# A change to a kernel

A Trainium2 kernel in Tile. Each change is traced through the code before it is run; then its result is given, and at the end why.

## The inputs

From the reference program:

~~~python
kernel_name = 'mk_conv_attn_hybrid_d2_conv_nchw384_d136e6'
~~~

The reference program's inputs, by name, type and shape:

~~~text
x: float32 [4, 384, 32, 32]
L0_conv_x_proj_weight: float32 [4, 44, 384]
L0_conv_dt_projs_weight: float32 [4, 384, 12]
L0_conv_dt_projs_bias: float32 [4, 384]
L0_conv_A_logs: float32 [1536, 16]
L0_conv_Ds: float32 [1536]
L0_conv_ln_weight: float32 [384]
L0_conv_ln_bias: float32 [384]
L1_attn_Wq: float32 [384, 384]
L1_attn_Wk: float32 [384, 384]
L1_attn_Wv: float32 [384, 384]
L1_ffn_gate_w: float32 [384, 4]
L1_ffn_gate_b: float32 [4]
L1_ffn_w1: float32 [4, 384, 1536]
L1_ffn_b1: float32 [4, 1536]
L1_ffn_w2: float32 [4, 1536, 384]
L1_ffn_b2: float32 [4, 384]
~~~

## The kernel

This version passes the check below.

~~~python
from contextlib import ExitStack
import concourse.bass as bass
import concourse.tile as tile
from concourse import mybir
from concourse.masks import make_identity
from concourse._compat import with_exitstack
F32 = mybir.dt.float32
AF = mybir.ActivationFunctionType
ALU = mybir.AluOpType
AX = mybir.AxisListType
PSUM = bass.MemoryType.PSUM
DRAM = bass.MemoryType.DRAM
P = 128
B = 4
C = 384
M = C // P
HW = 32
L = HW * HW
NH = L // 512
K = 4
N = 16
R = 12
E = 4
HID = 4 * C
NF = HID // P
BC0 = 32
XD = BC0 + 2 * N
NEG = -1.0e30
DJ = 32
NI = P // DJ
NQ = N // NI
NJ = P // DJ
NG = C // DJ
PAIRS = ((0, 2), (1, 3))
@with_exitstack
def hybrid_kernel(
    ctx: ExitStack,
    tc: tile.TileContext,
    x: bass.AP,
    w_x: bass.AP,
    w_dt: bass.AP,
    dt_bias: bass.AP,
    a_logs: bass.AP,
    d_skip: bass.AP,
    ln_w: bass.AP,
    ln_b: bass.AP,
    wq: bass.AP,
    wk: bass.AP,
    wv: bass.AP,
    gate_w: bass.AP,
    gate_b: bass.AP,
    w1: bass.AP,
    b1: bass.AP,
    w2: bass.AP,
    b2: bass.AP,
    group: bass.AP,
    out: bass.AP,
):
    nc = tc.nc
    const = ctx.enter_context(tc.tile_pool(name="const", bufs=1))
    dram = ctx.enter_context(tc.tile_pool(name="dram", bufs=1, space=DRAM))
    ident = const.tile([P, P], F32, tag="ident", name="ident")
    make_identity(nc, ident)
    mean_w = const.tile([P, P], F32, tag="mean_w", name="mean_w")
    nc.vector.memset(mean_w, 1.0 / C)
    eps = const.tile([P, 1], F32, tag="eps", name="eps")
    nc.vector.memset(eps, 1e-5)
    x1 = [dram.tile([P, M, L], F32, tag=f"x1_{b}", name=f"x1_{b}") for b in range(B)]
    def layernorm(psum, tmp, dst, src, name):
        mu = psum.tile([P, 512], F32, tag="pm", name=f"mu_{name}")
        for c in range(M):
            nc.tensor.matmul(mu, mean_w, src[:, c, :], start=(c == 0), stop=(c == M - 1))
        nc.vector.tensor_tensor(
            dst, src, mu.unsqueeze(1).to_broadcast([P, M, 512]), ALU.subtract
        )
        sq = tmp.tile([P, M, 512], F32, tag="ln_sq", name=f"sq_{name}")
        nc.scalar.activation(sq, dst, AF.Square)
        var = psum.tile([P, 512], F32, tag="pm", name=f"var_{name}")
        for c in range(M):
            nc.tensor.matmul(var, mean_w, sq[:, c, :], start=(c == 0), stop=(c == M - 1))
        rstd = tmp.tile([P, 512], F32, tag="ln_rstd", name=f"rstd_{name}")
        nc.scalar.activation(rstd, var, AF.Sqrt, bias=eps)
        nc.vector.reciprocal(rstd, rstd)
        nc.vector.tensor_tensor(
            dst, dst, rstd.unsqueeze(1).to_broadcast([P, M, 512]), ALU.mult
        )
    with ExitStack() as ph:
        wts = ph.enter_context(tc.tile_pool(name="s_w", bufs=1))
        one = ph.enter_context(tc.tile_pool(name="s_one", bufs=1))
        two = ph.enter_context(tc.tile_pool(name="s_two", bufs=2))
        bcp = ph.enter_context(tc.tile_pool(name="s_bc", bufs=3))
        dtp = ph.enter_context(tc.tile_pool(name="s_dt", bufs=6))
        hp = ph.enter_context(tc.tile_pool(name="s_h", bufs=4))
        scr = ph.enter_context(tc.tile_pool(name="s_scr", bufs=4, space=DRAM))
        ps_y = ph.enter_context(tc.tile_pool(name="s_psy", bufs=1, space=PSUM))
        ps_b = ph.enter_context(tc.tile_pool(name="s_psb", bufs=2, space=PSUM))
        ps_m = ph.enter_context(tc.tile_pool(name="s_psm", bufs=2, space=PSUM))
        def load_x(b):
            xn = one.tile([P, M, L], F32, tag="xn", name=f"xn_{b}")
            nc.sync.dma_start(xn, x[b].rearrange("(m p) l -> p m l", p=P))
            return xn
        first_x = load_x(0)
        grp = wts.tile([P, M, C], F32, tag="grp", name="grp")
        nc.scalar.dma_start(grp, group.rearrange("(c p) d -> p c d", p=P))
        wx = wts.tile([P, M, K, XD], F32, tag="wx", name="wx")
        nc.scalar.dma_start(wx, w_x.rearrange("(c p) k j -> p c k j", p=P))
        wdt = wts.tile([R, K, C], F32, tag="wdt", name="wdt")
        nc.scalar.dma_start(wdt, w_dt)
        dtb = wts.tile([P, K, M], F32, tag="dtb", name="dtb")
        nc.scalar.dma_start(dtb, dt_bias)
        lnw = wts.tile([P, M], F32, tag="lnw", name="lnw")
        nc.scalar.dma_start(lnw, ln_w)
        lnb = wts.tile([P, M], F32, tag="lnb", name="lnb")
        nc.scalar.dma_start(lnb, ln_b)
        dsk = wts.tile([P, M, K], F32, tag="dsk", name="dsk")
        nc.scalar.dma_start(dsk, d_skip)
        dsum = wts.tile([P, M], F32, tag="dsum", name="dsum")
        nc.vector.tensor_reduce(dsum, dsk, AX.X, ALU.add)
        a_raw = wts.tile([P, K * NG, N], F32, tag="a_raw", name="a_raw")
        for i in range(NI):
            nc.scalar.dma_start(
                a_raw[i * DJ : (i + 1) * DJ], a_logs.rearrange("(g d) n -> d g n", d=DJ)
            )
        a4 = wts.tile([P, K * NG, NQ], F32, tag="a4", name="a4")
        for i in range(NI):
            s = slice(i * DJ, (i + 1) * DJ)
            nc.vector.tensor_copy(
                a4[s], a_raw[s].rearrange("p g (q i) -> p g q i", i=NI)[:, :, :, i]
            )
        nc.scalar.activation(a4, a4, AF.Exp)
        nc.vector.tensor_scalar_mul(a4, a4, -1.0)
        sel = wts.tile([P, DJ], F32, tag="sel", name="sel")
        nc.vector.tensor_reduce(sel, ident.rearrange("p (i d) -> p d i", d=DJ), AX.X, ALU.add)
        def groupnorm(b, xn):
            st = two.tile([P, M, NH, 6], F32, tag="gn_st", name=f"gn_st_{b}")
            mv = two.tile([P, M, 2], F32, tag="gn_mv", name=f"gn_mv_{b}")
            for m in range(M):
                for h in range(NH):
                    nc.vector.bn_stats(st[:, m, h, :], xn[:, m, h * 512 : (h + 1) * 512])
                nc.vector.bn_aggr(mv[:, m, :], st[:, m].rearrange("p h s -> p (h s)"))
            def over_group(v, name):
                ps = ps_m.tile([P, 512], F32, tag="pm", name=f"gn_{name}_{b}")
                for m in range(M):
                    for c in range(M):
                        nc.tensor.matmul(
                            ps[:, m : m + 1],
                            grp[:, c, m * P : (m + 1) * P],
                            v[:, c : c + 1],
                            start=(c == 0),
                            stop=(c == M - 1),
                        )
                return ps[:, :M]
            mean_c = two.tile([P, M], F32, tag="gn_mc", name=f"gn_mc_{b}")
            nc.vector.tensor_copy(mean_c, mv[:, :, 0])
            mean = two.tile([P, M], F32, tag="gn_mean", name=f"gn_mean_{b}")
            nc.vector.tensor_copy(mean, over_group(mean_c, "mean"))
            dev = two.tile([P, M], F32, tag="gn_dev", name=f"gn_dev_{b}")
            nc.vector.tensor_sub(dev, mean_c, mean)
            nc.vector.tensor_mul(dev, dev, dev)
            nc.vector.tensor_add(dev, dev, mv[:, :, 1])
            rstd = two.tile([P, M], F32, tag="gn_rstd", name=f"gn_rstd_{b}")
            nc.scalar.activation(rstd, over_group(dev, "var"), AF.Sqrt, bias=eps)
            nc.vector.reciprocal(rstd, rstd)
            xt = one.tile([P, M, L], F32, tag="xt", name=f"xt_{b}")
            for m in range(M):
                nc.vector.tensor_scalar(
                    xn[:, m, :], xn[:, m, :], mean[:, m : m + 1], rstd[:, m : m + 1],
                    ALU.subtract, ALU.mult,
                )
                nc.scalar.copy(
                    xt[:, m, :].rearrange("p (w h) -> p w h", h=HW),
                    xn[:, m, :].rearrange("p (h w) -> p w h", w=HW),
                )
            return xt
        pend = {}
        def project_x(b, k):
            u = state[b][0] if k % 2 == 0 else state[b][1]
            xd = two.tile([XD, L], F32, tag=f"xd{k // 2}", name=f"xd_{b}_{k}")
            for h in range(NH):
                s = bass.ts(h, 512)
                ps = ps_m.tile([P, 512], F32, tag="pm", name=f"pxd_{b}_{k}_{h}")
                for c in range(M):
                    nc.tensor.matmul(
                        ps[:XD, :], wx[:, c, k, :], u[:, c, s], start=(c == 0), stop=(c == M - 1)
                    )
                nc.scalar.copy(xd[:, s], ps[:XD, :])
            rows = scr.tile([2, N, L], F32, tag="rows", name=f"rows_{b}_{k}")
            nc.sync.dma_start(rows.rearrange("j n l -> (j n) l"), xd[BC0:XD, :])
            dts = scr.tile([2, C, L], F32, tag="dts", name=f"dts_{b}_{k}")
            pend[b, k] = (u, xd, rows, dts)
        def project_dt(b, k, m):
            u, xd, rows, dts = pend[b, k]
            dt = two.tile([P, 2, L], F32, tag="dt", name=f"dt_{b}_{k}_{m}")
            for h in range(NH):
                s = bass.ts(h, 512)
                ps = ps_m.tile([P, 512], F32, tag="pm", name=f"pdt_{b}_{k}_{m}_{h}")
                nc.tensor.matmul(
                    ps, wdt[:, k, m * P : (m + 1) * P], xd[:R, s], start=True, stop=True
                )
                nc.scalar.activation(dt[:, 0, s], ps, AF.Softplus, bias=dtb[:, k, m : m + 1])
            nc.vector.tensor_mul(dt[:, 1, :], dt[:, 0, :], u[:, m, :])
            nc.scalar.dma_start(
                dts[:, m * P : (m + 1) * P, :].rearrange("j p l -> p j l"), dt
            )
        def spread_dt(b, k, g):
            dts = pend[b, k][3]
            out_ = []
            for j, tag in enumerate(("dt4", "du4")):
                t = dtp.tile([P, L], F32, tag=tag, name=f"{tag}_{b}_{k}_{g}")
                src = dts[j, g * DJ : (g + 1) * DJ, :]
                src = bass.AP(tensor=src.tensor, offset=src.offset, ap=[[0, NI], *src.ap])
                nc.sync.dma_start(t, src)
                out_.append(t)
            return out_
        def spread_bc(b, k, m, q):
            rows = pend[b, k][2]
            bc = bcp.tile([P, 2, L], F32, tag="bc", name=f"bc_{b}_{k}_{m}_{q}")
            for j in range(2):
                src = rows[j, q * NI : (q + 1) * NI, :]
                src = bass.AP(
                    tensor=src.tensor, offset=src.offset, ap=[src.ap[0], [0, DJ], src.ap[1]]
                )
                nc.sync.dma_start(bc[:, j, :], src)
            return bc
        def unit(b, k, m, q, j, dt4, du4, bc, y, first, last):
            g = m * NJ + j
            step = -1 if k >= 2 else 1
            name = f"{b}_{k}_{g}_{q}"
            da = two.tile([P, L], F32, tag="da", name=f"da_{name}")
            nc.scalar.activation(da, dt4, AF.Exp, scale=a4[:, k * NG + g, q : q + 1])
            v = ps_b.tile([P, L], F32, tag="v", name=f"v_{name}")
            nc.vector.tensor_tensor(v, du4, bc[:, 0, :], ALU.mult)
            h = hp.tile([P, L], F32, tag="h", name=f"h_{name}")
            nc.vector.tensor_tensor_scan(
                h[:, ::step], da[:, ::step], v[:, ::step], 0.0, op0=ALU.mult, op1=ALU.add
            )
            nc.gpsimd.tensor_tensor(h, h, bc[:, 1, :], ALU.mult)
            for half in range(NH):
                s = bass.ts(half, 512)
                nc.tensor.matmul(
                    y[j * DJ : (j + 1) * DJ, s], sel, h[:, s], start=first, stop=last,
                    tile_position=(0, j * DJ),
                )
        state = {}
        def ready_image(b):
            xn = first_x if b == 0 else load_x(b)
            state[b] = (xn, groupnorm(b, xn))
        def finish(b, yb, xr):
            for h in range(NH):
                s = bass.ts(h, 512)
                layernorm(ps_m, one, yb[:, :, s], yb[:, :, s], f"l0_{b}_{h}")
            for m in range(M):
                nc.scalar.activation(
                    yb[:, m, :], yb[:, m, :], AF.Gelu,
                    bias=lnb[:, m : m + 1], scale=lnw[:, m : m + 1],
                )
                nc.vector.tensor_add(xr[:, m, :], xr[:, m, :], yb[:, m, :])
            nc.scalar.dma_start(x1[b], xr)
        def preparation(b, pair):
            todo = []
            if pair == 0:
                todo.append(lambda: ready_image(b))
            ks = PAIRS[pair]
            for k in ks:
                todo.append(lambda k=k: project_x(b, k))
            for m in range(M):
                for k in ks:
                    todo.append(lambda k=k, m=m: project_dt(b, k, m))
            return todo
        stages = [(b, pair) for b in range(B) for pair in range(2)]
        todo = []
        for f in preparation(*stages[0]):
            f()
        yb = {}
        xr = {}
        for si, (b, pair) in enumerate(stages):
            if si + 1 < len(stages):
                todo.extend(preparation(*stages[si + 1]))
            count = 0
            for m in range(M):
                y = ps_y.tile([P, L], F32, tag="y", name=f"y_{b}_{pair}_{m}")
                for k in PAIRS[pair]:
                    dt4 = [spread_dt(b, k, m * NJ + j) for j in range(NJ)]
                    for q in range(NQ):
                        bc = spread_bc(b, k, m, q)
                        for j in range(NJ):
                            unit(
                                b, k, m, q, j, *dt4[j], bc, y,
                                k == PAIRS[pair][0] and q == 0, k == PAIRS[pair][1] and q == NQ - 1,
                            )
                            count += 1
                            if count % 8 == 4 and todo:
                                todo.pop(0)()
                if pair == 0:
                    if m == 0:
                        yb[b] = one.tile([P, M, L], F32, tag="yb", name=f"yb_{b}")
                        xr[b] = one.tile([P, M, L], F32, tag="xr", name=f"xr_{b}")
                        nc.scalar.dma_start(xr[b], x[b].rearrange("(m p) l -> p m l", p=P))
                    nc.vector.scalar_tensor_tensor(
                        yb[b][:, m, :], state[b][0][:, m, :], dsum[:, m : m + 1], y,
                        ALU.mult, ALU.add,
                    )
                else:
                    v = yb[b][:, m, :].rearrange("p (h w) -> p h w", w=HW)
                    nc.vector.tensor_tensor(
                        v, v, y.rearrange("p (w h) -> p h w", h=HW), ALU.add
                    )
            if pair == 1:
                todo.insert(0, lambda b=b: finish(b, yb[b], xr[b]))
        for f in todo:
            f()
    keep = ctx.enter_context(tc.tile_pool(name="keep", bufs=1))
    t2 = keep.tile([P, M, B * L], F32, tag="t2", name="t2")
    with ExitStack() as ph:
        wts = ph.enter_context(tc.tile_pool(name="a_w", bufs=1))
        one = ph.enter_context(tc.tile_pool(name="a_one", bufs=1))
        two = ph.enter_context(tc.tile_pool(name="a_two", bufs=2))
        small = ph.enter_context(tc.tile_pool(name="a_small", bufs=4))
        ps_m = ph.enter_context(tc.tile_pool(name="a_psm", bufs=2, space=PSUM))
        ps_s = ph.enter_context(tc.tile_pool(name="a_pss", bufs=2, space=PSUM))
        ps_t = ph.enter_context(tc.tile_pool(name="a_pst", bufs=1, space=PSUM))
        ps_o = ph.enter_context(tc.tile_pool(name="a_pso", bufs=1, space=PSUM))
        wqkv = wts.tile([P, 3, M, C], F32, tag="wqkv", name="wqkv")
        for j, src in enumerate((wq, wk, wv)):
            nc.scalar.dma_start(wqkv[:, j], src.rearrange("(c p) d -> p c d", p=P))
        causal = wts.tile([P, P], F32, tag="causal", name="causal")
        nc.gpsimd.memset(causal, 0.0)
        nc.gpsimd.affine_select(
            out=causal, in_=causal, compare_op=ALU.is_ge, fill=NEG, base=0,
            pattern=[[-1, P]], channel_multiplier=1,
        )
        scale = float(C) ** -0.5
        def load_t(b):
            xb = two.tile([P, M, L], F32, tag="xb", name=f"xb_{b}")
            nc.sync.dma_start(xb, x1[b])
            return xb
        nxt = load_t(0)
        for b in range(B):
            xb = nxt
            if b + 1 < B:
                nxt = load_t(b + 1)
            xn = one.tile([P, M, L], F32, tag="axn", name=f"axn_{b}")
            for h in range(NH):
                s = bass.ts(h, 512)
                layernorm(ps_m, two, xn[:, :, s], xb[:, :, s], f"at_{b}_{h}")
            qt = one.tile([P, M, L], F32, tag="qt", name=f"qt_{b}")
            kt = one.tile([P, M, L], F32, tag="kt", name=f"kt_{b}")
            for j, dst in ((0, qt), (1, kt)):
                for m in range(M):
                    for h in range(NH):
                        s = bass.ts(h, 512)
                        ps = ps_m.tile([P, 512], F32, tag="pm", name=f"pqk_{b}_{j}_{m}_{h}")
                        for c in range(M):
                            nc.tensor.matmul(
                                ps, wqkv[:, j, c, m * P : (m + 1) * P], xn[:, c, s],
                                start=(c == 0), stop=(c == M - 1),
                            )
                        if j == 0:
                            nc.scalar.copy(dst[:, m, s], ps)
                        else:
                            nc.vector.tensor_copy(dst[:, m, s], ps)
            vt = one.tile([P, L // P, C], F32, tag="vt", name=f"vt_{b}")
            for i in range(L // P):
                ps = ps_m.tile([P, 512], F32, tag="pm", name=f"pv_{b}_{i}")
                for c in range(M):
                    nc.tensor.matmul(
                        ps[:, :C], xn[:, c, i * P : (i + 1) * P], wqkv[:, 2, c, :],
                        start=(c == 0), stop=(c == M - 1),
                    )
                nc.vector.tensor_copy(vt[:, i, :], ps[:, :C])
            for h in range(NH):
                pt = two.tile([P, L // P, 512], F32, tag="pt", name=f"pt_{b}_{h}")
                for q in range(4):
                    i = 4 * h + q
                    wd = (i + 1) * P
                    ss = ps_s.tile([P, L], F32, tag="ss", name=f"ss_{b}_{i}")
                    for o in range(0, wd, 512):
                        e = min(wd, o + 512)
                        for c in range(M):
                            nc.tensor.matmul(
                                ss[:, o:e], qt[:, c, i * P : (i + 1) * P], kt[:, c, o:e],
                                start=(c == 0), stop=(c == M - 1),
                            )
                    nc.vector.tensor_add(ss[:, i * P : wd], ss[:, i * P : wd], causal)
                    nb = small.tile([P, 1], F32, tag="nb", name=f"nb_{b}_{i}")
                    nc.vector.tensor_reduce(nb, ss[:, :wd], AX.X, ALU.max)
                    nc.vector.tensor_scalar_mul(nb, nb, -scale)
                    pr = two.tile([P, L], F32, tag="pr", name=f"pr_{b}_{i}")
                    rs = small.tile([P, 1], F32, tag="rs", name=f"rs_{b}_{i}")
                    nc.scalar.activation(
                        pr[:, :wd], ss[:, :wd], AF.Exp, bias=nb, scale=scale, accum_out=rs
                    )
                    nc.vector.reciprocal(rs, rs)
                    nc.vector.tensor_scalar_mul(pr[:, :wd], pr[:, :wd], rs)
                    for j0 in range(0, i + 1, 4):
                        nj = min(4, i + 1 - j0)
                        tp = ps_t.tile([P, 4, P], F32, tag="tp", name=f"tp_{b}_{i}_{j0}")
                        for j in range(nj):
                            nc.tensor.transpose(
                                tp[:, j, :], pr[:, (j0 + j) * P : (j0 + j + 1) * P], ident
                            )
                        nc.any.tensor_copy(
                            pt[:, j0 : j0 + nj, q * P : (q + 1) * P], tp[:, :nj, :]
                        )
                nj = 4 * h + 4
                for m in range(M):
                    po = ps_o.tile([P, 512], F32, tag="po", name=f"po_{b}_{h}_{m}")
                    for j in range(nj):
                        o = max(0, j - 4 * h) * P
                        nc.tensor.matmul(
                            po[:, o:], vt[:, j, m * P : (m + 1) * P], pt[:, j, o:],
                            start=(j == 0), stop=(j == nj - 1),
                        )
                    nc.vector.tensor_add(
                        t2[:, m, b * L + h * 512 : b * L + (h + 1) * 512],
                        xb[:, m, h * 512 : (h + 1) * 512], po,
                    )
    with ExitStack() as ph:
        one = ph.enter_context(tc.tile_pool(name="f_one", bufs=1))
        two = ph.enter_context(tc.tile_pool(name="f_two", bufs=2))
        wp = ph.enter_context(tc.tile_pool(name="f_w", bufs=2))
        hid = ph.enter_context(tc.tile_pool(name="f_h", bufs=4))
        ps_m = ph.enter_context(tc.tile_pool(name="f_psm", bufs=1, space=PSUM))
        ps_h = ph.enter_context(tc.tile_pool(name="f_psh", bufs=3, space=PSUM))
        ps_o = ph.enter_context(tc.tile_pool(name="f_pso", bufs=4, space=PSUM))
        gw = one.tile([P, M, E], F32, tag="gw", name="gw")
        nc.scalar.dma_start(gw, gate_w.rearrange("(c p) e -> p c e", p=P))
        gb = one.tile([P, E], F32, tag="gb", name="gb")
        nc.scalar.dma_start(gb, gate_b.partition_broadcast(P))
        b1s = one.tile([P, E, NF], F32, tag="b1s", name="b1s")
        nc.scalar.dma_start(b1s, b1)
        b2s = one.tile([P, E, M], F32, tag="b2s", name="b2s")
        nc.scalar.dma_start(b2s, b2)
        def load_expert(e):
            w1s = wp.tile([P, M, HID], F32, tag="w1s", name=f"w1s_{e}")
            nc.sync.dma_start(w1s, w1[e].rearrange("(c p) f -> p c f", p=P))
            w2s = wp.tile([P, NF, C], F32, tag="w2s", name=f"w2s_{e}")
            nc.sync.dma_start(w2s, w2[e].rearrange("(f p) d -> p f d", p=P))
            return w1s, w2s
        weights = {0: load_expert(0), 1: load_expert(1)}
        NT = B * L
        NC = NT // 512
        NTT = NT // P
        xn = one.tile([P, M, NT], F32, tag="fxn", name="fxn")
        sc = one.tile([P, NTT, E], F32, tag="sc", name="sc")
        for h in range(NC):
            s = bass.ts(h, 512)
            layernorm(ps_m, two, xn[:, :, s], t2[:, :, s], f"ff_{h}")
            pg = ps_h.tile([P, 512], F32, tag="ph", name=f"pg_{h}")
            for q in range(4):
                i = 4 * h + q
                for c in range(M):
                    nc.tensor.matmul(
                        pg[:, q * E : (q + 1) * E], xn[:, c, i * P : (i + 1) * P], gw[:, c, :],
                        start=(c == 0), stop=(c == M - 1),
                    )
            nc.vector.tensor_tensor(
                sc[:, 4 * h : 4 * h + 4, :],
                pg[:, : 4 * E].rearrange("p (q e) -> p q e", e=E),
                gb.unsqueeze(1).to_broadcast([P, 4, E]),
                ALU.add,
            )
        def spread(v):
            return v.unsqueeze(2).to_broadcast([P, NTT, E])
        red = one.tile([P, NTT], F32, tag="red", name="red")
        nc.vector.tensor_reduce(red, sc, AX.X, ALU.max)
        nc.vector.tensor_tensor(sc, sc, spread(red), ALU.subtract)
        nc.scalar.activation(sc, sc, AF.Exp)
        nc.vector.tensor_reduce(red, sc, AX.X, ALU.add)
        nc.vector.reciprocal(red, red)
        nc.vector.tensor_tensor(sc, sc, spread(red), ALU.mult)
        cnt = one.tile([P, NTT, E], F32, tag="cnt", name="cnt")
        cmp = one.tile([P, NTT, E], F32, tag="cmp", name="cmp")
        nc.vector.memset(cnt, 0.0)
        for d in range(E):
            other = sc[:, :, d : d + 1]
            if d > 0:
                nc.vector.tensor_tensor(
                    cmp[:, :, :d], other.to_broadcast([P, NTT, d]), sc[:, :, :d], ALU.is_gt
                )
                nc.vector.tensor_add(cnt[:, :, :d], cnt[:, :, :d], cmp[:, :, :d])
            if d < E - 1:
                nc.vector.tensor_tensor(
                    cmp[:, :, d + 1 :], other.to_broadcast([P, NTT, E - 1 - d]),
                    sc[:, :, d + 1 :], ALU.is_ge,
                )
                nc.vector.tensor_add(cnt[:, :, d + 1 :], cnt[:, :, d + 1 :], cmp[:, :, d + 1 :])
        mk = one.tile([P, NTT, E], F32, tag="mk", name="mk")
        nc.vector.scalar_tensor_tensor(mk, cnt, 1.5, sc, ALU.is_lt, ALU.mult)
        nc.vector.tensor_reduce(red, mk, AX.X, ALU.add)
        nc.vector.tensor_scalar_add(red, red, 1e-9)
        nc.vector.reciprocal(red, red)
        nc.vector.tensor_tensor(mk, mk, spread(red), ALU.mult)
        acc = {}
        def hidden(e, h, f):
            ph_ = ps_h.tile([P, 512], F32, tag="ph", name=f"ph_{e}_{h}_{f}")
            w1s = weights[e][0]
            for c in range(M):
                nc.tensor.matmul(
                    ph_, w1s[:, c, f * P : (f + 1) * P], xn[:, c, h * 512 : (h + 1) * 512],
                    start=(c == 0), stop=(c == M - 1),
                )
            ht = hid.tile([P, 512], F32, tag="ht", name=f"ht_{e}_{h}_{f}")
            nc.scalar.activation(ht, ph_, AF.Gelu, bias=b1s[:, e, f : f + 1])
            return ht
        def project(e, h, f, ht):
            w2s = weights[e][1]
            s = bass.ts(h, 512)
            if f == 0:
                acc["y"] = [
                    ps_o.tile([P, 512], F32, tag="po", name=f"fy_{e}_{h}_{m}") for m in range(M)
                ]
                pw = ps_m.tile([P, 512], F32, tag="pm", name=f"pw_{e}_{h}")
                for q in range(4):
                    nc.tensor.matmul(
                        pw[:, q * P : (q + 1) * P],
                        mk[:, 4 * h + q, e : e + 1].to_broadcast([P, P]), ident,
                        start=True, stop=True,
                    )
                acc["w"] = two.tile([P, 512], F32, tag="tw", name=f"tw_{e}_{h}")
                nc.vector.tensor_copy(acc["w"], pw)
            for m in range(M):
                nc.tensor.matmul(
                    acc["y"][m], w2s[:, f, m * P : (m + 1) * P], ht,
                    start=(f == 0), stop=(f == NF - 1),
                )
            if f == NF - 1:
                for m in range(M):
                    tmp = two.tile([P, 512], F32, tag="fo", name=f"fo_{e}_{h}_{m}")
                    nc.vector.scalar_tensor_tensor(
                        tmp, acc["y"][m], b2s[:, e, m : m + 1], acc["w"], ALU.add, ALU.mult
                    )
                    nc.gpsimd.tensor_tensor(t2[:, m, s], t2[:, m, s], tmp, ALU.add)
                if e == E - 1:
                    b, o = h // NH, (h % NH) * 512
                    nc.sync.dma_start(
                        out[b, :, o : o + 512].rearrange("(m p) l -> p m l", p=P), t2[:, :, s]
                    )
                if h == NC - 1 and e + 2 < E:
                    weights[e + 2] = load_expert(e + 2)
        pending = None
        for e in range(E):
            for h in range(NC):
                for f in range(NF):
                    ht = hidden(e, h, f)
                    if pending is not None:
                        project(*pending)
                    pending = (e, h, f, ht)
        project(*pending)
def kernel(**inputs):
    import numpy as np
    import concourse.bacc as bacc
    from concourse.bass_utils import run_bass_kernel_spmd
    g = {n: np.asarray(v) for n, v in inputs.items()}
    f32 = np.float32
    def tiled(v):
        v = v.reshape(*v.shape[:-1], -1, P)
        return np.moveaxis(v, -1, 0)
    wx = np.zeros((C, K, XD), f32)
    proj = np.transpose(g["L0_conv_x_proj_weight"], (2, 0, 1))
    wx[:, :, :R] = proj[:, :, :R]
    wx[:, :, BC0:] = proj[:, :, R:]
    channel = np.arange(C) // (C // 32)
    group = np.where(channel[:, None] == channel[None, :], f32(32.0 / C), f32(0.0)).astype(f32)
    arrays = {
        "x": g["x"].reshape(B, C, L),
        "w_x": wx,
        "w_dt": np.transpose(g["L0_conv_dt_projs_weight"], (2, 0, 1)),
        "dt_bias": tiled(g["L0_conv_dt_projs_bias"]),
        "a_logs": g["L0_conv_A_logs"],
        "d_skip": np.transpose(tiled(g["L0_conv_Ds"].reshape(K, C)), (0, 2, 1)),
        "ln_w": tiled(g["L0_conv_ln_weight"]),
        "ln_b": tiled(g["L0_conv_ln_bias"]),
        "wq": g["L1_attn_Wq"],
        "wk": g["L1_attn_Wk"],
        "wv": g["L1_attn_Wv"],
        "gate_w": g["L1_ffn_gate_w"],
        "gate_b": g["L1_ffn_gate_b"],
        "w1": g["L1_ffn_w1"],
        "b1": tiled(g["L1_ffn_b1"]),
        "w2": g["L1_ffn_w2"],
        "b2": tiled(g["L1_ffn_b2"]),
        "group": group,
    }
    nc = bacc.Bacc("TRN2", target_bir_lowering=False, num_devices=1)
    in_map, args = {}, []
    for name, a in arrays.items():
        a = np.ascontiguousarray(a)
        in_map[f"in_{name}"] = a
        args.append(
            nc.dram_tensor(f"in_{name}", a.shape, mybir.dt.from_np(a.dtype), kind="ExternalInput").ap()
        )
    args.append(nc.dram_tensor("out_0", (B, C, L), F32, kind="ExternalOutput").ap())
    with tile.TileContext(nc) as tc:
        hybrid_kernel(tc, *args)
    r = run_bass_kernel_spmd(nc, [in_map], core_ids=[0])
    return r.results[0]["out_0"].reshape(B, C, HW, HW)
~~~

## The check

Each version is built for the chip and then run in the instruction-level simulator with its race detector on. The run must end, and the outputs must be finite and agree with the reference within bounds. A version can fail by a data race, a semaphore race, a deadlock, NaN or inf, wrong values, a read of memory that it has not written, or a refusal by the build. The simulator fills memory that was never written with NaN and refuses most reads of bytes that still belong to an earlier tile. Tile gives a tile its slot at its first write; tiles of one tag take their slots in the order in which the code first writes them, while other ready work may be reordered; a deadlock over slots is found when the kernel is built.

## Change 1, to the kernel above

~~~diff
--- before.py
+++ after.py
@@ -91,6 +91,7 @@
         bcp = ph.enter_context(tc.tile_pool(name="s_bc", bufs=3))
         dtp = ph.enter_context(tc.tile_pool(name="s_dt", bufs=6))
         hp = ph.enter_context(tc.tile_pool(name="s_h", bufs=4))
+        dap = ph.enter_context(tc.tile_pool(name="s_da", bufs=3))
         scr = ph.enter_context(tc.tile_pool(name="s_scr", bufs=4, space=DRAM))
         ps_y = ph.enter_context(tc.tile_pool(name="s_psy", bufs=1, space=PSUM))
         ps_b = ph.enter_context(tc.tile_pool(name="s_psb", bufs=2, space=PSUM))
@@ -116,21 +117,24 @@
         nc.scalar.dma_start(dsk, d_skip)
         dsum = wts.tile([P, M], F32, tag="dsum", name="dsum")
         nc.vector.tensor_reduce(dsum, dsk, AX.X, ALU.add)
-        a_raw = wts.tile([P, K * NG, N], F32, tag="a_raw", name="a_raw")
+        a_raw = one.tile([P, K * NG, N], F32, tag="xt", name="a_raw")
         for i in range(NI):
-            nc.scalar.dma_start(
-                a_raw[i * DJ : (i + 1) * DJ], a_logs.rearrange("(g d) n -> d g n", d=DJ)
+            nc.scalar.dma_start(a_raw[i::NI], a_logs.rearrange("(g d) n -> d g n", d=DJ))
+        nc.scalar.activation(a_raw, a_raw, AF.Exp)
+        state_i = wts.tile([P, NI], F32, tag="state_i", name="state_i")
+        nc.vector.tensor_reduce(
+            state_i, ident.rearrange("p (d i) -> p i d", i=NI), AX.X, ALU.add
+        )
+        nc.vector.tensor_scalar_mul(state_i, state_i, -1.0)
+        a4 = wts.tile([P, K * NG, NQ], F32, tag="a4", name="a4")
+        nc.vector.memset(a4, 0.0)
+        for i in range(NI):
+            nc.vector.scalar_tensor_tensor(
+                a4, a_raw.rearrange("p g (q i) -> p g q i", i=NI)[:, :, :, i],
+                state_i[:, i : i + 1], a4, ALU.mult, ALU.add,
             )
-        a4 = wts.tile([P, K * NG, NQ], F32, tag="a4", name="a4")
-        for i in range(NI):
-            s = slice(i * DJ, (i + 1) * DJ)
-            nc.vector.tensor_copy(
-                a4[s], a_raw[s].rearrange("p g (q i) -> p g q i", i=NI)[:, :, :, i]
-            )
-        nc.scalar.activation(a4, a4, AF.Exp)
-        nc.vector.tensor_scalar_mul(a4, a4, -1.0)
         sel = wts.tile([P, DJ], F32, tag="sel", name="sel")
-        nc.vector.tensor_reduce(sel, ident.rearrange("p (i d) -> p d i", d=DJ), AX.X, ALU.add)
+        nc.vector.tensor_reduce(sel, ident.rearrange("p (d i) -> p d i", i=NI), AX.X, ALU.add)
         def groupnorm(b, xn):
             st = two.tile([P, M, NH, 6], F32, tag="gn_st", name=f"gn_st_{b}")
             mv = two.tile([P, M, 2], F32, tag="gn_mv", name=f"gn_mv_{b}")
@@ -208,7 +212,7 @@
             for j, tag in enumerate(("dt4", "du4")):
                 t = dtp.tile([P, L], F32, tag=tag, name=f"{tag}_{b}_{k}_{g}")
                 src = dts[j, g * DJ : (g + 1) * DJ, :]
-                src = bass.AP(tensor=src.tensor, offset=src.offset, ap=[[0, NI], *src.ap])
+                src = bass.AP(tensor=src.tensor, offset=src.offset, ap=[src.ap[0], [0, NI], src.ap[1]])
                 nc.sync.dma_start(t, src)
                 out_.append(t)
             return out_
@@ -217,30 +221,49 @@
             bc = bcp.tile([P, 2, L], F32, tag="bc", name=f"bc_{b}_{k}_{m}_{q}")
             for j in range(2):
                 src = rows[j, q * NI : (q + 1) * NI, :]
-                src = bass.AP(
-                    tensor=src.tensor, offset=src.offset, ap=[src.ap[0], [0, DJ], src.ap[1]]
-                )
+                src = bass.AP(tensor=src.tensor, offset=src.offset, ap=[[0, DJ], *src.ap])
                 nc.sync.dma_start(bc[:, j, :], src)
             return bc
-        def unit(b, k, m, q, j, dt4, du4, bc, y, first, last):
+        def front(t):
+            b, k, m, q, j = t["at"]
             g = m * NJ + j
-            step = -1 if k >= 2 else 1
-            name = f"{b}_{k}_{g}_{q}"
-            da = two.tile([P, L], F32, tag="da", name=f"da_{name}")
-            nc.scalar.activation(da, dt4, AF.Exp, scale=a4[:, k * NG + g, q : q + 1])
-            v = ps_b.tile([P, L], F32, tag="v", name=f"v_{name}")
-            nc.vector.tensor_tensor(v, du4, bc[:, 0, :], ALU.mult)
-            h = hp.tile([P, L], F32, tag="h", name=f"h_{name}")
+            name = t["name"] = f"{b}_{k}_{g}_{q}"
+            t["da"] = dap.tile([P, L], F32, tag="da", name=f"da_{name}")
+            nc.scalar.activation(t["da"], t["dt4"], AF.Exp, scale=a4[:, k * NG + g, q : q + 1])
+            t["v"] = ps_b.tile([P, L], F32, tag="v", name=f"v_{name}")
+            return nc.vector.tensor_tensor(t["v"], t["du4"], t["bc"][:, 0, :], ALU.mult)
+        def middle(t):
+            step = -1 if t["at"][1] >= 2 else 1
+            t["h"] = hp.tile([P, L], F32, tag="h", name=f"h_{t['name']}")
             nc.vector.tensor_tensor_scan(
-                h[:, ::step], da[:, ::step], v[:, ::step], 0.0, op0=ALU.mult, op1=ALU.add
+                t["h"][:, ::step], t["da"][:, ::step], t["v"][:, ::step], 0.0,
+                op0=ALU.mult, op1=ALU.add,
             )
-            nc.gpsimd.tensor_tensor(h, h, bc[:, 1, :], ALU.mult)
+        def back(t, after):
+            h, j = t["h"], t["at"][4]
+            product = nc.gpsimd.tensor_tensor(h, h, t["bc"][:, 1, :], ALU.mult)
+            if after is not None:
+                tc.add_manual_dep(
+                    product.ins, after.ins.name,
+                    mybir.DependencyInfo(mybir.DependencyClass.Sync, mybir.DependencyReason.DATA),
+                    reason="beside a scan",
+                )
             for half in range(NH):
                 s = bass.ts(half, 512)
                 nc.tensor.matmul(
-                    y[j * DJ : (j + 1) * DJ, s], sel, h[:, s], start=first, stop=last,
-                    tile_position=(0, j * DJ),
-                )
+                    t["y"][j * DJ : (j + 1) * DJ, s], sel, h[:, s],
+                    start=t["first"], stop=t["last"], tile_position=(0, j * DJ),
+                )
+            if t["then"] is not None:
+                t["then"]()
+        flow = []
+        def push(t):
+            flow.append(t)
+            done = front(t) if t is not None else None
+            if len(flow) > 2 and flow[-3] is not None:
+                back(flow[-3], done)
+            if len(flow) > 1 and flow[-2] is not None:
+                middle(flow[-2])
         state = {}
         def ready_image(b):
             xn = first_x if b == 0 else load_x(b)
@@ -277,6 +300,20 @@
             if si + 1 < len(stages):
                 todo.extend(preparation(*stages[si + 1]))
             count = 0
+            def evict(b=b, pair=pair, m=0, y=None):
+                if pair == 0:
+                    nc.vector.scalar_tensor_tensor(
+                        yb[b][:, m, :], state[b][0][:, m, :], dsum[:, m : m + 1], y,
+                        ALU.mult, ALU.add,
+                    )
+                    return
+                v = yb[b][:, m, :].rearrange("p (h w) -> p h w", w=HW)
+                nc.vector.tensor_tensor(v, v, y.rearrange("p (w h) -> p h w", h=HW), ALU.add)
+                if m == M - 1:
+                    todo.insert(0, lambda: finish(b, yb[b], xr[b]))
+            if pair == 0:
+                yb[b] = one.tile([P, M, L], F32, tag="yb", name=f"yb_{b}")
+                xr[b] = one.tile([P, M, L], F32, tag="xr", name=f"xr_{b}")
             for m in range(M):
                 y = ps_y.tile([P, L], F32, tag="y", name=f"y_{b}_{pair}_{m}")
                 for k in PAIRS[pair]:
@@ -284,29 +321,20 @@
                     for q in range(NQ):
                         bc = spread_bc(b, k, m, q)
                         for j in range(NJ):
-                            unit(
-                                b, k, m, q, j, *dt4[j], bc, y,
-                                k == PAIRS[pair][0] and q == 0, k == PAIRS[pair][1] and q == NQ - 1,
-                            )
+                            last = k == PAIRS[pair][1] and q == NQ - 1
+                            push(dict(
+                                at=(b, k, m, q, j), dt4=dt4[j][0], du4=dt4[j][1], bc=bc, y=y,
+                                first=k == PAIRS[pair][0] and q == 0, last=last,
+                                then=(lambda m=m, y=y, f=evict: f(m=m, y=y))
+                                if last and j == NJ - 1 else None,
+                            ))
                             count += 1
                             if count % 8 == 4 and todo:
                                 todo.pop(0)()
-                if pair == 0:
-                    if m == 0:
-                        yb[b] = one.tile([P, M, L], F32, tag="yb", name=f"yb_{b}")
-                        xr[b] = one.tile([P, M, L], F32, tag="xr", name=f"xr_{b}")
-                        nc.scalar.dma_start(xr[b], x[b].rearrange("(m p) l -> p m l", p=P))
-                    nc.vector.scalar_tensor_tensor(
-                        yb[b][:, m, :], state[b][0][:, m, :], dsum[:, m : m + 1], y,
-                        ALU.mult, ALU.add,
-                    )
-                else:
-                    v = yb[b][:, m, :].rearrange("p (h w) -> p h w", w=HW)
-                    nc.vector.tensor_tensor(
-                        v, v, y.rearrange("p (w h) -> p h w", h=HW), ALU.add
-                    )
-            if pair == 1:
-                todo.insert(0, lambda b=b: finish(b, yb[b], xr[b]))
+            if pair == 0:
+                nc.scalar.dma_start(xr[b], x[b].rearrange("(m p) l -> p m l", p=P))
+        push(None)
+        push(None)
         for f in todo:
             f()
     keep = ctx.enter_context(tc.tile_pool(name="keep", bufs=1))
~~~

### Trace

1. Hunks in the diff's order.
- New SBUF pool `s_da`, bufs=3, for tag "da", which leaves `two`.
- `a_raw` moves to pool `one`, tag "xt". Its DMAs write partitions `i::NI`. `state_i` is new, `a4` is built by masked sums, and `sel` has a new pattern.
- `spread_dt` and `spread_bc` swap their zero-step dims.
- `unit` becomes `front`, `middle`, `back` and `push`, with a manual dependency from v to product.
- The drain of `y` becomes `evict`, called from `back`. `yb`/`xr` tiles are named at stage start, the `xr` DMA follows the m loop, `finish` is queued by `evict`, and two `push(None)` calls end the phase.

2. Partition layout. Before, p = i*32 + d; now it should be p = 4*d + i, with DJ=32 and NI=4.
- `spread_dt` has ap [[L,32],[0,4],[1,L]], so partition 4d+i gets channel d.
- `spread_bc` has [[0,32],[L,4],[1,L]], so partition 4d+i gets row 4q+i. Both are 128 x 1024 elements. The two AP forms have traded places, and the counts match `t` and `bc[:, j, :]`.
- `sel` reduces "p (d i) -> p d i" over i: sel[p,d]=1 where p//4==d. For p=5, d=1 and i=1.
- The matmul output partition j*32+d is channel m*128+32j+d, as `evict` needs. The layouts agree.

3. `a4`. `a_logs` is 1536 x 16, and its view is [32,48,16]. `a_raw[i::NI]` is partitions i, i+4, ..., i+124: 32 of them, so shape [32,48,16].
- Is a partition step of 4 legal? The one-row step rule in the Trainium skill's SBUF page binds compute engines. These are DMAs, and the step sits in dim 0, where its DMA page says the partition is taken from.
- Together i=0..3 cover all 128 partitions before `nc.scalar.activation(a_raw, a_raw, AF.Exp)`, so nothing unwritten is read.
- `state_i` is [P,4], 1 where p%4==i, then negated.
- `a4` starts at 0.0 and receives (exp * state_i) + a4 four times. Three addends are zero and one is -exp(A[4q+i]). Inputs [P,48,4] and [P,48,4] match, all in SBUF at partition 0, and the scalar is [P,1]. The in-place in1 matches the output element for element.
- The index `k * NG + g`, with row k*384+32g+d, is unchanged.

4. Slot of tag "xt", bufs=1. `a_raw` is first written in setup; `xt_0` is first written in `groupnorm(0)`, which `preparation(*stages[0])` calls later. The last reader of `a_raw` is the fourth `scalar_tensor_tensor`, traced earlier and dependent on nothing from groupnorm. The slot is 12288 B against 3072 B needed. No cycle.

5. SBUF per partition, in bytes, rounding small tiles to 32.
- const: 512+512+32 = 1056.
- wts: 4608+3072+6144+768+128 plus 64+32+32+64+32+32 = 14976.
- one: 4*12288+6144+2048 = 57344.
- two: 2*(4096+4096+8192+160+5*32) = 33408.
- bc: 3*8192 = 24576. dt4/du4: 12*4096 = 49152. h: 16384. da: 12288.
- The sum is 209184. The Trainium skill's SBUF page gives about 208 KiB, so about 3,600 B remain. PSUM stays 2+4+2 = 8 banks.

6. Push by hand.
- Push 0: front(0).
- Push 1: front(1), middle(0).
- Push 2: front(2), back(0), middle(1).
- Push n: front(n), back(n-2), middle(n-1).
- v has 2 slots. v_2 needs v_0 free, and scan 0 was traced in push 1. Live are v_n and v_{n-1}.
- da has 3 slots with at most two live. h has 4; h_4 needs h_0, whose matmuls came in push 2.
- Each name `t["h"]`, `t["v"]`, `t["da"]` is set one push before its reader.

7. bc lifetime. One bc serves 4 units, and its last product comes two pushes later, after the next bc is loaded. Three slots: at most two are live in trace order. dt4/du4 are read only by `front`, so at a new k all old ones have their readers traced; six slots serve four new tiles. Holding references in `flow` adds no accessor.

8. Could the manual edge close a loop? product(n-2) waits for the v multiply of n.
- That multiply needs the v slot (scan n-2), du4 and bc_n. The bc slot needs products of three q back, at least nine units earlier.
- Those products wait on multiplies at least seven units back, so the chain descends.
- The `after` instruction is traced before the product. If the edge were read the other way, v_n would wait for product(n-2), which needs only scan(n-2) and its bc. That also descends. Data edges remain Tile's own.

9. y, bufs=1. Let L be the last unit of an m.
- Push L+2 runs back(L), then `t["then"]()`, which reads y.
- Push L+3 runs back(L+1), the first matmul into the next y.
- So the drain is traced before the next tile's first write. `start` remains on k=PAIRS[pair][0], q=0 per j; each j is its own 32-partition quadrant and each half its own bank, so no group clears another's bits.

10. Closures. `then` binds m, y and f=evict; `evict` binds b and pair by default. The inner `lambda: finish(b, yb[b], xr[b])` takes evict's own b. A late call in stage si+1 keeps stage si's values.

11. Late evict against the todo list. For (b,0), m=2, evict falls at push count 2 of stage (b,1). `ready_image(b+1)` pops at count 4, so the xn reader precedes the reload. For (b,1), m=2, evict falls at count 2 of (b+1,0) and inserts finish(b) at index 0, popped at count 4. The stage has 96 units and 12 pops, against at most 9 preparation items plus finish. All preparation is done before its stage.

12. yb and xr, one slot each. `yb[b+1]` is named at stage start while `yb[b]` is still live. Does that steal the slot? The slot is taken at first write, which is evict m=0 at count 34; finish(b) was traced at count 4. `xr[b+1]` is first written by the DMA after the m loop, also after finish(b), and is read only in finish(b+1).

13. The end. `push(None)` stands outside the stage loop. The first runs back(N-1) and middle(N), the second back(N) with `done` None, then evict, which queues finish(3). `for f in todo` runs it. Every unit gets all three parts, and x1[3] is written.

14. Engines. v is written by Vector into PSUM as fp32 and read by Vector's scan as the only PSUM tensor. The product runs on GpSimd with SBUF only. `evict` uses one PSUM input. All are legal by the Trainium skill's PSUM page.

15. Weighing. No fault was found. The riskiest new access is the late `evict` against the single-slot y and yb; it closes on `back` calling `then` before the next unit's first matmul. Smaller residual risks are the stepped partition slice in the DMA and the builder's acceptance of the manual Sync edge. The forecast is a pass.

Verdict before the run: it passes the check (chance of passing: 87 in 100).

### Result

The version passed the check.

## Why change 1 passed

A near version read memory that it had not written, or went out of bounds:

~~~text
RuntimeError: Attempt to read data for sbuf tensor yb_0_271 (id: 37) accessed memory that's uninitialized
~~~

From that version to this one:

~~~diff
--- before.py
+++ after.py
@@ -326,5 +326,5 @@
                                 at=(b, k, m, q, j), dt4=dt4[j][0], du4=dt4[j][1], bc=bc, y=y,
                                 first=k == PAIRS[pair][0] and q == 0, last=last,
-                                then=(lambda m=m, y=y: evict(m=m, y=y))
+                                then=(lambda m=m, y=y, f=evict: f(m=m, y=y))
                                 if last and j == NJ - 1 else None,
                             ))
~~~

The change lets the drain of `y` run two pushes after its last unit. For m=2 that falls in the next stage, after `def evict(b=b, pair=pair, m=0, y=None)` has rebound the name. `then=(lambda m=m, y=y, f=evict: f(m=m, y=y))` stores the stage's own function when the dict is made, and its defaults carry that stage's `b` and `pair`.

The near version differs only there: its lambda looks `evict` up when called. For stage (0, 0), m=2, it is called at the second push of stage (0, 1) and finds `pair` 1. It then adds `y` into `v` from `yb[0][:, 2, :]`. Only the pair-0 branch, `scalar_tensor_tensor`, writes that slice without first reading it, and it never ran for m=2. Hence the uninitialized read of `yb_0_271`. The message names the tensor, not the instruction; the tie to this line comes from the one-hunk difference.

The deciding rule comes from the code: a Python closure resolves a free name at call time, a default at definition. In the original kernel the drain stood inline in the m loop, under the current `b` and `pair`. That the near version would also misdirect later stages is not run.

On a chip. No chip run of this version is shown, and a pass in the simulator leaves that open.

The trace in hindsight. The forecast was right. Step 10 decided it: "`then` binds m, y and f=evict", and "A late call in stage si+1 keeps stage si's values". Step 11 supplies the crossing, "push count 2 of stage (b,1)", which is where the near version reads the unwritten slice. Recounted: 32 units per m give the first drain at count 34; 96 units give 12 pops; SBUF is 209184 bytes, leaving about 3,600; PSUM is 8 banks. Step 8 rested partly on a guess about the edge's direction and tested both; the pass shows the build accepts the edge and finds no cycle. It also settles, for the build and simulator, the stepped DMA slice `a_raw[i::NI]`.

To carry over. When a software pipeline defers a callback past the loop iteration that made it, check that every name it uses that is rebound before the call, the function's own name included, is bound when the callback is created.
